# A change to a kernel

A Trainium2 kernel in raw Bass. Each change is traced through the code before it is run; then its result is given, and at the end why.

## The inputs

The reference program's inputs, by name, type and shape:

~~~text
x: float32 [50000, 128]
src: int32 [50000]
dst: int32 [50000]
L0_gnn_coeffs_t: float32 [3]
L0_gnn_lin_weight: float32 [3, 128, 128]
L0_gnn_lin_bias: float32 [3, 128]
L0_gnn_att_src: float32 [3, 1, 4, 32]
L0_gnn_att_dst: float32 [3, 1, 4, 32]
L1_gnn_W1: float32 [256, 128]
L1_gnn_b1: float32 [128]
L1_gnn_W2: float32 [128, 1]
L1_gnn_b2: float32 [1]
L1_gnn_Wl: float32 [128, 128]
L1_gnn_bl: float32 [128]
~~~

## The kernel

This version passes the check below. Parts that the changes do not touch are left out, as marked.

~~~python
import concourse.bass as bass
from concourse import mybir
from contextlib import ExitStack
F32 = mybir.dt.float32
I32 = mybir.dt.int32
ALU = mybir.AluOpType
ACT = mybir.ActivationFunctionType
AX = mybir.AxisListType
P = 128
N = 50000
E = 50000
D = 128
HEADS = 4
CH = D // HEADS
SLICES = 3
EPS = 1e-5
SLOPE = 0.2
BIG = 1e38
EC = 14
T = 2 * EC * -(-E // (P * 2 * EC))
ECHUNKS = T // EC
SLOTS = EC + 1
SRC_BUFS = 4
PAD_DST = P * T - 1
SKIP = 1 << 17
LAST_FULL = (P - 1) * T
REST = E - LAST_FULL
NC = 10
NB = 6
NB_OUT = 10
NCHUNKS = N // (P * NC)
TAIL = N - NCHUNKS * P * NC
NGROUP = 3
NGROUPS = -(-NC // NGROUP)
assert SRC_BUFS == 4 and ECHUNKS % SRC_BUFS == 0 and NGROUPS == 4
assert 0 < T - NCHUNKS * NC <= NGROUP
XT = D + HEADS
XD = D + HEADS
HW = D + 2
# ... lines 40 to 45 stand in the diff
    eng.wait_ge(sem, value)
def wait_apart(eng, past, sem, value):
    wait_past(eng, sem, value)
    if not isinstance(value, int):
        eng.sem_inc(past, 1)
class Chunk:
    def __init__(self, c, buf, turn, parts=P, tiles=NC):
        self.c, self.buf, self.turn, self.parts, self.tiles = c, buf, turn, parts, tiles
    def rows(self, table, cols):
        if self.parts == P:
            part = table[bass.ds(self.c * (P * NC), P * NC), cols]
        else:
            part = table[NCHUNKS * P * NC:N, cols]
        return part.rearrange("(p j) f -> p j f", p=self.parts)
    def group(self, g):
        return self.c * NGROUPS + g, g % 2, g * NGROUP, min(NGROUP, self.tiles - g * NGROUP)
    def groups(self):
        return -(-self.tiles // NGROUP)
def uses(buf, buffers):
    return len(range(buf, NCHUNKS + 1, buffers))
def node_chunks(eng, body, lead, buffers):
    def at(c):
        if 0 <= c < NCHUNKS:
            return Chunk(c, c % buffers, c // buffers)
        return Chunk(c, c % buffers, c // buffers, parts=TAIL, tiles=1) if c == NCHUNKS else None
    turns = (NCHUNKS - lead) // buffers
    for c in range(-lead, buffers):
        body(*(at(c + i) for i in range(lead + 1)))
    with eng.Fori(1, turns) as k:
        for h in range(buffers):
            body(*(Chunk(buffers * k + (h + i), (h + i) % buffers, k + (h + i) // buffers) for i in range(lead + 1)))
    for c in range(buffers * turns, NCHUNKS + 1):
        body(*(at(c + i) for i in range(lead + 1)))
LAG = 3
assert ((NCHUNKS - 2) // NB * NB + 2 - LAG + NB) * NC <= T + 2 * EC
# ... lines 81 to 128 left out
    def sb(self, name, shape, dt=F32):
        return self.ctx.enter_context(self.nc.sbuf_tensor(name, shape, dt))
# ... lines 131 to 137 left out
class Const:
    def __init__(self, m):
        self.ident = m.sb("ident", [P, P])
        self.ones = m.sb("ones", [P, P])
        self.before = m.sb("before", [P, P])
# ... lines 143 to 159 left out
        self.pool_past = m.sem("pool_past")
        self.sp_past = m.sem("sp_past")
        self.trash = m.sb("trash", [P, 1])
# ... lines 163 to 171 left out
class First:
# ... lines 173 to 181 left out
    def pick(self, pool, k, by_src, c, b):
        wait_apart(pool, k.pool_past, self.ready, c + 1)
        for j in range(EC):
            pool.indirect_dma_start(self.rows[b][:, j, :], None, by_src[:, :],
                                    bass.IndirectOffsetOnAxis(self.at[b][:, j:j + 1], 0)).then_inc(self.picked[b], 16)
class Joint:
    W = D + HEADS
    def __init__(self, m):
# ... lines 190 to 194 left out
        self.same = [m.sb(f"j_same{i}", [P, 2, P]) for i in range(2)]
# ... lines 196 to 199 left out
        self.cnt = m.sb("j_cnt", [P, 2])
# ... lines 201 to 203 left out
    def keys(self, v, k, e, link):
# ... lines 205 to 209 left out
        link(v.tensor_tensor(flat[:, 0:1], first, last, op=ALU.is_equal))
        v.tensor_tensor(flat[:, 1:2], flat[:, 0:1], k.trash[:, :], op=ALU.mult)
# ... lines 212 to 215 left out
    def matches(self, v, k, key_rows, link):
        key, flat, cnt, far, edge0 = self.key, self.flat, self.cnt, self.far, self.edge0
        for i in range(2):
            link(v.tensor_scalar(self.same[i][:, :, :], key_rows, key[:, i:i + 1], None, op0=ALU.is_equal))
        for i in range(2):
            v.tensor_scalar(self.pen[i][:, :, :], self.same[i][:, :, :], -1.0, BIG, op0=ALU.add, op1=ALU.mult)
        v.tensor_reduce(cnt[:, 1:2], self.same[1][:, 0, :], AX.X, ALU.max)
        link(v.tensor_tensor(self.scrap[:, :], self.same[0][:, 0, :], k.upto[:, :], op=ALU.mult))
        v.tensor_scalar(edge0[:, :], k.trash[:, :], float(1 - N), float(T), op0=ALU.add, op1=ALU.mult)
        link(v.tensor_reduce(cnt[:, 0:1], self.scrap[:, :], AX.X, ALU.add))
        v.tensor_scalar(flat[:, 3:4], cnt[:, 1:2], -1.0, 1.0, op0=ALU.mult, op1=ALU.add)
        v.tensor_tensor(edge0[:, :], edge0[:, :], self.head_len[:, :], op=ALU.subtract)
        link(v.tensor_scalar(flat[:, 0:1], cnt[:, 0:1], 1.0, None, op0=ALU.is_equal))
        link(v.tensor_tensor(flat[:, 1:2], flat[:, 3:4], flat[:, 2:3], op=ALU.mult))
        for i in range(2):
            ins = v.scalar_tensor_tensor(out=far[:, i:i + 1], in0=key[:, i:i + 1], scalar=-float(SKIP), in1=flat[:, i:i + 1],
                                         op0=ALU.add, op1=ALU.mult)
        link(v.scalar_tensor_tensor(out=edge0[:, :], in0=edge0[:, :], scalar=-float(SKIP), in1=flat[:, 2:3],
                                    op0=ALU.add, op1=ALU.mult))
        for i in range(2):
            v.tensor_scalar(self.put[i][:, :], far[:, i:i + 1], float(SKIP), None, op0=ALU.add)
        link(v.tensor_scalar(self.h_put[:, :], edge0[:, :], float(SKIP), None, op0=ALU.add))
# ... lines 238 to 250 left out
def opening(nc, m, k, e, src, dst, flag, coeffs, lin_weight, lin_bias, att_src, att_dst, w1, b1, w2, b2, wl, bl):
    ahead = m.sb("ahead", [P, 1], I32)
# ... lines 253 to 261 left out
    with nc.Block(no_gpsimd_drain=True) as block:
        @block.sync
        def _(sp):
            wait_apart(sp, k.sp_past, blank, 1)
# ... lines 266 to 269 left out
            with nc.allow_non_contiguous_dma(reason="the last edge of every row, once"):
                sp.dma_start(ahead[1:EVEN + 1, :], rows(dst)[0:EVEN, T - 1:T]).then_inc(dst_in, 16)
                sp.dma_start(ahead[EVEN + 1:P, :], rows(dst)[EVEN:P - 1, T - 1:T]).then_inc(dst_in, 16)
# ... lines 273 to 276 left out
            wait_apart(sp, k.sp_past, src_in, 48)
        @block.scalar
        def _(act):
# ... lines 280 to 297 left out
        def _(pool):
            wait_apart(pool, k.pool_past, k.filled, 1)
            nc.gpsimd.affine_select(out=k.ident[:, :], in_=k.ones[:, :], pattern=[[-1, P]], compare_op=ALU.is_equal,
                                    fill=0.0, base=0, channel_multiplier=1).then_inc(k.drawn, 1)
            nc.gpsimd.affine_select(out=k.before[:, :], in_=k.ones[:, :], pattern=[[1, P]], compare_op=ALU.is_gt,
                                    fill=0.0, base=0, channel_multiplier=-1).then_inc(k.drawn, 1)
            nc.gpsimd.affine_select(out=k.upto[:, :], in_=k.ones[:, :], pattern=[[-1, P]], compare_op=ALU.is_ge,
                                    fill=0.0, base=0, channel_multiplier=1).then_inc(k.drawn, 1)
            nc.gpsimd.iota(k.trash[:, :], pattern=[[0, 1]], base=N, channel_multiplier=1,
                           allow_small_or_imprecise_dtypes=True).then_inc(k.drawn, 1)
            wait_apart(pool, k.pool_past, k.drawn, 4)
        @block.vector
        def _(v):
# ... lines 311 to 313 left out
            v.memset(ahead[0:1, :], 0).then_inc(blank, 1)
            v.memset(k.ones[:, :], 1.0).then_inc(k.filled, 1)
            v.memset(k.eps[:, :], EPS).then_inc(k.filled, 1)
            v.wait_ge(dst_in, 16 * 5)
            v.tensor_copy(ahead_f[:, :], ahead[:, :])
# ... lines 319 to 323 left out
            v.tensor_reduce(fall[:, :], falls[:, :], AX.X, ALU.max).then_inc(step, 1)
# ... lines 325 to 329 left out
        def _(pe):
            pe.wait_ge(step, 3)
            pe.matmul(ps_f[0:1, 0:1], fall[:, :], k.ones[:, 0:1], start=True, stop=True).then_inc(counted, 1)
def edges_sorted(nc, m, k, e, flag, by_low, by_dst):
# ... lines 334 to 351 left out
    with nc.Block(no_gpsimd_drain=True) as block:
        @block.gpsimd
        def _(pool):
            with pool.If(pool.value_load(flag[0:1, 0:1], min_val=0, max_val=P) != 0):
                nc.gpsimd.iota(number_i[:, :], pattern=[[1, RADIX]], base=0, channel_multiplier=0).then_inc(numbered, 1)
                for n, radix, table in passes:
                    with pool.Fori(0, T) as t:
                        wait_apart(pool, k.pool_past, ready, n * T + t + 1)
                        pool.indirect_dma_start(table[:, :], bass.IndirectOffsetOnAxis(at_i[:, 0:1], 0), pair[:, :],
                                                None).then_inc(sent, 16)
                        wait_apart(pool, k.pool_past, sent, 16 * (n * T + t + 1))
                        pool.sem_inc(taken, 1)
        @block.sync
        def _(sp):
            with sp.If(sp.value_load(flag[0:1, 0:1], min_val=0, max_val=P) != 0):
                for n, radix, table in passes:
                    wait_apart(sp, k.sp_past, taken, (n + 1) * T)
                    sp.dma_start(pairs[:, :, :], table.rearrange("(p t) two -> p t two", t=T)).then_inc(back, 16)
                    wait_apart(sp, k.sp_past, back, 16 * (n + 1))
        @block.tensor
        def _(pe):
            with pe.If(pe.value_load(flag[0:1, 0:1], min_val=0, max_val=P) != 0):
                for n, radix, table in passes:
                    pe.wait_ge(counted, n + 1)
                    pe.matmul(ps_c[:, 0:radix], k.ones[:, :], count[:, 0:radix], start=True, stop=True)
# ... lines 377 to 379 left out
        def _(v):
            with v.If(v.value_load(flag[0:1, 0:1], min_val=0, max_val=P) != 0):
# ... lines 382 to 390 left out
                for n, radix, table in passes:
# ... lines 392 to 399 left out
                    with v.Fori(0, T) as t:
                        v.scalar_tensor_tensor(out=count[:, 0:radix], in0=number[:, 0:radix],
                                               scalar=bucket[:, bass.ds(t, 1)], in1=count[:, 0:radix],
                                               op0=ALU.is_equal, op1=ALU.add).then_inc(step, 1)
# ... lines 404 to 413 left out
                    with v.Fori(0, T) as t:
                        v.scalar_tensor_tensor(out=scrap[:, 0:radix], in0=number[:, 0:radix],
                                               scalar=bucket[:, bass.ds(t, 1)], in1=place[:, 0:radix],
                                               op0=ALU.is_equal, op1=ALU.mult, accum_out=at[:, :]).then_inc(step, 1)
                        v.scalar_tensor_tensor(out=place[:, 0:radix], in0=number[:, 0:radix],
                                               scalar=bucket[:, bass.ds(t, 1)], in1=place[:, 0:radix],
                                               op0=ALU.is_equal, op1=ALU.add).then_inc(step, 1)
                        v.wait_ge(step, 2 * t + (base + 2))
                        v.tensor_copy(at_i[:, :], at[:, :])
                        v.tensor_copy(pair[:, :], pairs[:, bass.ds(t, 1), :].rearrange("p one two -> p (one two)")).then_inc(ready, 1)
# ... lines 424 to 430 left out
def k_ones(k, n):
    return k.ones[:, 0:1].to_broadcast([P, n])
def norm_stats(v, x, stats, parts, tiles):
    for j in tiles:
        ins = v.bn_stats(stats[0:parts, j, :], x(j))
# ... lines 436 to 447 left out
def nodes_in(nc, m, k, e, first, joint, x, by_src, by_dst, pairs, spent):
# ... lines 449 to 498 left out
    with nc.Block(no_gpsimd_drain=True) as block:
        @block.sync
        def _(sp):
            def body(now, _1, _2, _3, _4, coming):
                if now and now.node:
                    ch = now.node
                    part = (slice(0, ch.parts), slice(0, ch.tiles))
                    wait_apart(sp, k.sp_past, mul_kept, ch.c * NGROUPS + ch.groups())
                    sp.dma_start(ch.rows(by_src, slice(0, XT)), src_rows[ch.buf][part]).then_inc(src_stored[ch.buf], 16)
                    sp.dma_start(ch.rows(pairs, slice(0, PAIR)), pair_rows[ch.buf][part]).then_inc(stored[ch.buf], 16)
                if now and now.edge:
                    ch = now.edge
                    wait_apart(sp, k.sp_past, e_kept, ch.c + 1)
                    sp.dma_start(by_dst[:, bass.ds(ch.c * NC, columns(ch)), :],
                                 dst_rows[ch.buf][:, 0:columns(ch), :]).then_inc(e_stored[ch.buf], 16)
                if coming and coming.node:
                    ch = coming.node
                    wait_apart(sp, k.sp_past, src_stored[ch.buf], 16 * ch.turn)
                    wait_apart(sp, k.sp_past, stored[ch.buf], 16 * ch.turn)
# ... lines 518 to 521 left out
            for h in range(-(-EC // NC)):
                wait_apart(sp, k.sp_past, e_stored[h], 16)
            sp.dma_start(first.dst[0][:, :, :], by_dst[:, 0:EC, :]).then_inc(first.streamed[0], 16)
            for h in range(NB):
                wait_apart(sp, k.sp_past, stored[h], 16 * uses(h, NB))
                wait_apart(sp, k.sp_past, e_stored[h], 16 * uses(h, NB))
        @block.gpsimd
        def _(pool):
            def body(_0, _1, _2, _3, coming):
                if coming:
                    wait_apart(pool, k.pool_past, indexed, coming.c + 1)
                    wait_apart(pool, k.pool_past, e_stored[coming.buf], 16 * coming.turn)
# ... lines 534 to 538 left out
            for h in range(NB):
                wait_apart(pool, k.pool_past, src_stored[h], 16 * uses(h, NB))
            first.pick(pool, k, by_src, 0, 0)
        @block.vector
        def _(v):
            def weights():
# ... lines 545 to 561 left out
                v.tensor_scalar(bias_wide[:, :], k.ones[:, :], cols[:, 0:1], None, op0=ALU.mult).then_inc(spread, 1)
# ... lines 563 to 567 left out
            def marks():
# ... lines 569 to 580 left out
                v.tensor_scalar(in_head[:, :], e.dst_f[:, :], e.dst_f[:, 0:1], None, op0=ALU.is_equal)
                link(v.tensor_scalar(in_tail[:, :], e.dst_f[:, :], e.dst_f[:, T - 1:T], None, op0=ALU.is_equal))
                v.tensor_scalar(e.reset[:, :], starts[:, :], -BIG, None, op0=ALU.mult)
                v.tensor_scalar(e.go_on_rev[:, ::-1], e.last[:, :], -1.0, 1.0, op0=ALU.mult, op1=ALU.add)
                v.tensor_reduce(joint.head_len[:, :], in_head[:, :], AX.X, ALU.add)
# ... lines 586 to 589 left out
                link(v.scalar_tensor_tensor(out=work[:, :], in0=e.dst_f[:, :], scalar=-float(SKIP), in1=work[:, :],
                                            op0=ALU.add, op1=ALU.mult))
                v.tensor_scalar(e.put[:, :], work[:, :], float(SKIP), None, op0=ALU.add)
                link(v.tensor_scalar(starts[:, :], e.dst_f[:, :], float(N), float(N + P - 1), op0=ALU.is_ge, op1=ALU.mult))
                v.tensor_tensor(e.key_rev[:, 0:T][:, ::-1], starts[:, :], src_f[:, :], op=ALU.max)
                link(v.tensor_scalar(e.pick_rev[:, 0:T][:, ::-1], src_f[:, :], 2.0, 1.0, op0=ALU.mult, op1=ALU.add))
                joint.keys(v, k, e, link)
# ... lines 597 to 651 left out
            def keep(ch, g):
# ... lines 653 to 657 left out
                if g == 0:
                    v.wait_ge(biased, ch.c + 1)
                    v.tensor_copy(pair_rows[ch.buf][0:p, 0:ch.tiles, D:HW],
                                  small[ch.buf][0:p, 6:8, 0:ch.tiles].rearrange("p two j -> p j two"))
# ... lines 662 to 689 left out
            v.tensor_scalar(e.dst_pick[:, 0:T], e.dst_f[:, :], float(N - 1), None, op0=ALU.min).then_inc(limited, 1)
# ... lines 691 to 702 left out
        def _(act):
            def turn(slot, g):
# ... lines 705 to 712 left out
                if edge and g < edge.groups():
                    q, b, _, _ = edge.group(g)
# ... lines 715 to 719 left out
            def norm(slot, g):
                node, edge, s = slot.node, slot.edge, small[slot.buf]
                if node and g < node.groups():
                    p = node.parts
                    q, b, j0, n = node.group(g)
                    for j in range(j0, j0 + n):
# ... lines 726 to 728 left out
                if edge and g < edge.groups():
                    j0, n = edge_group(edge, g)
                    for j in range(j0, j0 + n):
# ... lines 732 to 752 left out
        def _(pe):
# ... lines 754 to 756 left out
            def turn_over(slot, g):
# ... lines 758 to 766 left out
                if edge and g < edge.groups():
                    q, b, _, _ = edge.group(g)
# ... lines 769 to 774 left out
            def multiply(slot, g):
# ... lines 776 to 785 left out
                if edge and g < edge.groups():
                    q, b, _, _ = edge.group(g)
# ... lines 788 to 812 left out
def attention(nc, m, k, e, first, spent, x, by_src, by_dst, pairs, h_rev, sums, joint):
    TG = 4
    tgroups = [(j, min(TG, EC - j)) for j in range(0, EC, TG)]
    NT = len(tgroups)
    assert NT % 2 == 0
# ... lines 818 to 839 left out
    turned = [m.sb(f"at_turned{i}", [P, TG, P]) for i in range(2)]
    blank = m.sb("blank", [P, EC, AGG])
# ... lines 842 to 883 left out
    with nc.Block(no_gpsimd_drain=True) as block:
        @block.gpsimd
        def _(pool):
# ... lines 887 to 890 left out
            def pick(c, b):
                first.pick(pool, k, by_src, c, b)
            def put_rows(c, b):
                for j in range(EC):
                    if j % TG == 0:
                        wait_apart(pool, k.pool_past, rows_done, NT * c + j // TG + 1)
                    pool.indirect_dma_start(pairs[:, :], bass.IndirectOffsetOnAxis(put_at[b][:, j:j + 1], 0),
                                            out_rows[b][:, j, :], None, bounds_check=N - 1,
                                            oob_is_err=False).then_inc(put[b], 16)
            LEAD = SRC_BUFS - 1
            for c in range(1, LEAD):
                pick(c, c)
            with pool.Fori(0, ECHUNKS // SRC_BUFS - 1) as t:
                for h in range(SRC_BUFS):
                    put_rows(SRC_BUFS * t + h, h % 2)
                    pick(SRC_BUFS * t + (h + LEAD), (h + LEAD) % SRC_BUFS)
            for c in range(ECHUNKS - SRC_BUFS, ECHUNKS):
# ... lines 908 to 910 left out
                if c + LEAD < ECHUNKS:
                    pick(c + LEAD, (c + LEAD) % SRC_BUFS)
            wait_apart(pool, k.pool_past, j_ready, 1)
            for i in range(2):
                pool.indirect_dma_start(pairs[:, :], bass.IndirectOffsetOnAxis(joint.put[i][:, 0:1], 0), j_rows[i][:, :], None,
                                        bounds_check=N - 1, oob_is_err=False).then_inc(j_out, 16)
            for b in range(2):
                wait_apart(pool, k.pool_past, h_out[b], 16 * (ECHUNKS // 2))
            pool.indirect_dma_start(h_rev.rearrange("p t f -> (p t) f"), bass.IndirectOffsetOnAxis(joint.h_put[:, 0:1], 0),
                                    j_h[1][:, :], None, bounds_check=P * T - 1, oob_is_err=False).then_inc(j_out, 16)
            for b in range(2):
                wait_apart(pool, k.pool_past, put[b], PUTS * (ECHUNKS // 2))
            wait_apart(pool, k.pool_past, j_out, 48)
        @block.sync
        def _(sp):
            def chunk(c, b, turn, b4, turn4):
                if not (isinstance(c, int) and c < 2):
                    wait_apart(sp, k.sp_past, ready, c + (SRC_BUFS - 1))
# ... lines 929 to 931 left out
                else:
                    wait_apart(sp, k.sp_past, cleared, 1)
                wait_apart(sp, k.sp_past, picked[b4], PICKS * (turn4 + 1))
                sp.dma_start(sums[bass.ds(c * (P * EC), P * EC), :].rearrange("(p j) f -> p (j f)", p=P),
                             blank[:, :, :].rearrange("p j f -> p (j f)")).then_inc(zeroed, 16)
            def store_h(c, b):
                wait_apart(sp, k.sp_past, norm_done, NT * (c + 1))
# ... lines 939 to 943 left out
            sp.dma_start(sums[P * T:P * T + P, :], blank[:, 0, :]).then_inc(zeroed, 16)
            wait_apart(sp, k.sp_past, zeroed, 16 * (ECHUNKS + 1))
            for b in range(2):
                wait_apart(sp, k.sp_past, h_out[b], 16 * (ECHUNKS // 2))
            wait_apart(sp, k.sp_past, j_h_kept, 2)
            sp.dma_start(h_rev[:, 0:1, :].rearrange("p one f -> p (one f)"), j_h[0][:, :]).then_inc(j_tails_out, 16)
            wait_apart(sp, k.sp_past, j_tails_out, 16)
        @block.vector
        def _(v):
# ... lines 953 to 962 left out
            def chunk(c, b, turn, b4, turn4):
# ... lines 964 to 1023 left out
                wait_past(v, norm_done, NT * c)
# ... lines 1025 to 1038 left out
                v.tensor_reduce(caught_sum[:, :], caught[:, :, :], AX.X, ALU.add)
                v.tensor_reduce(few_sum[:, :, :], few[:, :, :, :], AX.X, ALU.add).then_inc(step, 1)
                at(13)
                v.wait_ge(scaled, c + 1)
                v.tensor_copy(out[:, :, D:HW], s[:, 6:8, :].rearrange("p two j -> p j two"))
                head = joint.head
                v.tensor_tensor(head[:, 0:D], head[:, 0:D], caught_sum[:, :], op=ALU.add)
                v.tensor_tensor(head[:, D:D + 2 * HEADS], head[:, D:D + 2 * HEADS],
                                few_sum[:, :, :].rearrange("p two h -> p (two h)"), op=ALU.add).then_inc(step, 1)
                for g, (j, n) in enumerate(tgroups):
                    v.wait_ge(mul_done, NT * c + g + 1)
# ... lines 1050 to 1062 left out
            for i in range(2):
# ... lines 1064 to 1066 left out
                link(v.tensor_reduce(j_top[i][:, :], j_cand[:, :, :], AX.X, ALU.max))
# ... lines 1068 to 1113 left out
        def _(act):
            one = k.ones[:, 0:1].to_broadcast([P, EC])
# ... lines 1116 to 1118 left out
            def chunk(c, b, turn):
# ... lines 1120 to 1130 left out
                wait_past(act, turn_done, NT * (c - 1))
                for j0, n in tgroups:
                    for j in range(j0, j0 + n):
# ... lines 1134 to 1136 left out
                for g, (j, n) in enumerate(tgroups):
                    act.wait_ge(turn_done, NT * c + g + 1)
                    wait_past(act, mul_done, NT * c + g - 1)
# ... lines 1140 to 1151 left out
        def _(pe):
            def chunk(c, b, turn):
                def turn_over(g):
                    j, n = tgroups[g]
                    pe.wait_ge(norm_done, NT * c + g + 1)
                    wait_past(pe, turn_kept, NT * c + g)
# ... lines 1158 to 1161 left out
                for g, (j, n) in enumerate(tgroups):
                    if g + 1 < NT:
                        turn_over(g + 1)
                    pe.wait_ge(turn_kept, NT * c + g + 1)
                    wait_past(pe, rows_done, NT * c + g - 1)
                    for i in range(n):
                        ins = pe.matmul(ps_p[g % 2][:, i * D:(i + 1) * D], turned[g % 2][:, i, :], k.w1_src[:, :], start=True, stop=True)
                    ins.then_inc(mul_done, 1)
            edge_chunks(pe, chunk)
            pe.wait_ge(set_up, 2)
            for hd in range(HEADS):
                for i in range(2):
                    ins = pe.transpose(j_m[:, (2 * hd + i) * P:(2 * hd + i + 1) * P],
                                       j_part[i][:, D + hd:D + hd + 1].to_broadcast([P, P]), k.ident[:, :])
            ins.then_inc(j_peaks, 1)
            pe.wait_ge(j_stage, 2)
            for i in range(2):
                for j in range(2):
                    ins = pe.matmul(j_s[:, i * W:(i + 1) * W], joint.same[j][:, i, :], j_scaled[:, j, :], start=(j == 0), stop=(j == 1))
            ins.then_inc(j_summed, 1)
            pe.wait_ge(turn_kept, NT * ECHUNKS)
            for i in range(2):
                pe.wait_ge(j_h_kept, 2)
                pe.transpose(ps_t[:, i * P:(i + 1) * P], j_h[i][:, :], k.ident[:, :]).then_inc(j_muls, 1)
            pe.wait_ge(j_stage, 5)
            for i in range(2):
                pe.matmul(ps_t[:, 256 + i * D:256 + (i + 1) * D], j_ht[i][:, :], k.w1_src[:, :], start=True, stop=True).then_inc(j_muls, 1)
def messages(nc, m, k, e, ahead, pairs, h_rev, sums):
    TG = 4
    tgroups = [(j, min(TG, EC - j)) for j in range(0, EC, TG)]
    NT = len(tgroups)
    VG = 3
    vgroups = [(j, min(VG, EC - j)) for j in range(0, EC, VG)]
    NV = len(vgroups)
    h_in = [m.sb(f"me_h{i}", [P, EC, D]) for i in range(2)]
    prod = [m.sb(f"me_prod{i}", [P, EC, HW]) for i in range(2)]
    out = [m.sb(f"me_out{i}", [P, EC, AGG]) for i in range(2)]
    at_in = [m.sb(f"me_at{i}", [P, EC], I32) for i in range(2)]
    at_out = [m.sb(f"me_to{i}", [P, EC], I32) for i in range(2)]
    keys = [m.sb(f"me_keys{i}", [P, EC]) for i in range(2)]
    ends = m.sb("me_ends", [P, D, SLOTS])
# ... lines 1203 to 1211 stand in the diff
    less = m.sb("me_less", [P, EC])
    to_f = m.sb("me_to_f", [P, EC])
    logit = m.sb("me_logit", [P, EC])
    msg = m.sb("me_msg", [P, EC, AGG])
    ps_t = m.ps("me_ps_t")
    ps_q = [m.ps(f"me_ps_q{i}") for i in range(2)]
    ps_r = m.ps("me_ps_r")
    ps_v = [m.ps(f"me_ps_v{i}") for i in range(2)]
    held = m.ps("me_held", 2)
    HF = D // 2
    keep = held[:, 0:HF * SLOTS].rearrange("p (f j) -> p f j", f=HF)
    mask = held[:, HF * SLOTS:HF * SLOTS + EC]
    assert HF * SLOTS + EC <= 2 * 512
    landed = m.sems("me_landed", 2)
    picked = m.sems("me_picked", 2)
    added = m.sem("me_added")
    ready, set_up, ends_in, keep_in, scanned = (m.sem("me_indices"), m.sem("me_set_up"), m.sem("me_ends_in"),
                                                m.sem("me_keep_in"), m.sem("me_scanned"))
    turn_done, turn_kept, q_done, q_kept, r_done, r_kept = (m.sem("me_turn_done"), m.sem("me_turn_kept"), m.sem("me_q_done"),
                                                            m.sem("me_q_kept"), m.sem("me_r_done"), m.sem("me_r_kept"))
    step, dotted, masked, msg_done, to_done, v_done, v_kept, free = (
        m.sem("me_step"), m.sem("me_dotted"), m.sem("me_masked"), m.sem("me_msg_done"), m.sem("me_to_done"),
        m.sem("me_v_done"), m.sem("me_v_kept"), m.sem("me_out_free"))
    STEPS = 4 + NT
    halves = pairs.rearrange("n (two f) -> (n two) f", two=2)
    PIECES = 7
    LATE = 8
# ... lines 1239 to 1245 stand in the diff
        with eng.Fori(1, ECHUNKS // 2 - 1) as k:
            body(2 * k, 0, k)
            body(2 * k + 1, 1, k)
        body(ECHUNKS - 2, 0, ECHUNKS // 2 - 1)
        body(ECHUNKS - 1, 1, ECHUNKS // 2 - 1, after=False)
    with nc.Block(no_gpsimd_drain=True) as block:
        @block.gpsimd
        def _(pool):
# ... lines 1254 to 1263 stand in the diff
                if ahead:
                    wait_apart(pool, k.pool_past, ready, c + 3)
# ... lines 1266 to 1276 stand in the diff
                    pick(b, j)
            chunk(0, 0)
            chunk(1, 1)
            with pool.Fori(1, ECHUNKS // 2 - 1) as t:
                chunk(2 * t, 0)
                chunk(2 * t + 1, 1)
            chunk(ECHUNKS - 2, 0, ahead=False)
            chunk(ECHUNKS - 1, 1, ahead=False)
            wait_apart(pool, k.pool_past, added, 16 * EC * ECHUNKS)
        @block.sync
        def _(sp):
            def chunk(c, b, paced=True, fetches=()):
                wait_apart(sp, k.sp_past, ends_in, c - 1)
                for i in range(PIECES):
                    if paced:
                        wait_apart(sp, k.sp_past, added, 16 * (EC * (c - PACE) + 2 * i - LEAD))
                    js = slice(i * (EC // PIECES), (i + 1) * (EC // PIECES))
                    sp.dma_start(h_in[b][:, js, :], h_rev[:, bass.ds(c * EC + i * (EC // PIECES), EC // PIECES), :]).then_inc(landed[b], 16)
                    if i < len(fetches):
                        ahead.fetch(sp, pairs, fetches[i])
            for c in range(PACE + 1):
                chunk(c, c % 2, paced=False)
            with sp.Fori((PACE + 1) // 2, (ECHUNKS - LATE) // 2) as t:
                chunk(2 * t, 0)
                chunk(2 * t + 1, 1)
            for i in range(LATE):
                c = ECHUNKS - LATE + i
                chunk(c, c % 2, fetches=range(FETCHES * i // LATE, FETCHES * (i + 1) // LATE))
        @block.vector
        def _(v):
            def indices(c, b):
                v.tensor_copy(keys[b][:, :], e.key_rev[:, bass.ds(c * EC, EC)])
                v.tensor_copy(at_in[b][:, :], e.pick_rev[:, bass.ds(c * EC, EC)]).then_inc(ready, 1)
            def match(c, b):
                for g, (j0, n) in enumerate(tgroups):
                    v.wait_ge(r_done, NT * c + g + 1)
                    if g == 0:
                        wait_past(v, v_done, NV * (c - 1))
                    for i in range(n):
# ... lines 1316 to 1336 stand in the diff
            def chunk(c, b, turn, after=True):
                base = c * STEPS
                def at(n):
                    v.wait_ge(step, base + n)
                wait_past(v, scanned, c)
                v.wait_ge(ends_in, c + 1)
                v.tensor_copy(ends[:, :, 0:1], xn[1 - b][:, :, EC:SLOTS]).then_inc(step, 1)
                v.wait_ge(keep_in, c + 1)
                at(1)
                for fs in (slice(0, HF), slice(HF, D)):
                    ins = v.tensor_tensor_scan(xn[b][:, fs, :].rearrange("p f j -> p (f j)"), held[:, 0:HF * SLOTS],
# ... lines 1348 to 1354 stand in the diff
                at(3)
                v.tensor_tensor(to_f[:, :], once[:, :], less[:, :], op=ALU.mult).then_inc(step, 1)
                opening = isinstance(c, int) and c == 0
                if after and not opening:
                    match(c + 1, 1 - b)
                at(4)
                if not (isinstance(c, int) and c < 2):
                    v.wait_ge(added, 16 * EC * (c - 1))
                v.tensor_tensor(at_out[b][:, :], to_f[:, :], spill[:, :], op=ALU.add).then_inc(to_done, 1)
                v.wait_ge(picked[b], 16 * EC * (turn + 1))
                z = prod[b]
                for g, (j, n) in enumerate(tgroups):
                    js = slice(j, j + n)
                    v.wait_ge(q_done, NT * c + g + 1)
                    v.tensor_tensor(z[:, js, 0:D], z[:, js, 0:D], ps_q[g % 2][:, 0:n * D].rearrange("p (j f) -> p j f", j=n),
                                    op=ALU.add).then_inc(q_kept, 1)
                    v.wait_ge(q_kept, NT * c + g + 1)
                    v.scalar_tensor_tensor(out=z[:, js, 0:D], in0=z[:, js, 0:D], scalar=0.0,
                                           in1=k.w2[:, :].unsqueeze(1).to_broadcast([P, n, D]), op0=ALU.max,
                                           op1=ALU.mult).then_inc(step, 1)
                at(4 + NT)
                v.tensor_reduce(logit[:, :], z[:, :, 0:D], AX.X, ALU.add).then_inc(dotted, 1)
                v.wait_ge(dotted, c + 1)
                indices(c + 2, b)
                v.wait_ge(masked, c + 1)
                wait_past(v, v_done, NV * c)
                v.tensor_scalar(msg[:, :, D], mask, 2.0, None, op0=ALU.mult)
                v.tensor_tensor(msg[:, :, 0:D], xn[b][:, :, 1:SLOTS].rearrange("p f j -> p j f"),
                                mask.unsqueeze(2).to_broadcast([P, EC, D]), op=ALU.mult).then_inc(msg_done, 1)
                if opening:
                    match(c + 1, 1 - b)
            chunks_but_last(v, chunk)
        @block.scalar
        def _(act):
            def spread(c, b, turn):
# ... lines 1390 to 1396 left out
            def chunk(c, b, turn, after=True):
                for g, (j, n) in enumerate(tgroups):
                    act.wait_ge(turn_done, NT * c + g + 1)
                    wait_past(act, q_done, NT * c + g - 1)
# ... lines 1401 to 1407 left out
                if not (isinstance(c, int) and c < 2):
                    act.wait_ge(added, 16 * EC * (c - 1))
                for g, (j, n) in enumerate(vgroups):
                    q = NV * c + g
                    act.wait_ge(v_done, q + 1)
                    act.activation(out[b][:, j:j + n, :], ps_v[(NV * b + g) % 2][:, 0:n * AGG].rearrange("p (j f) -> p j f", j=n),
                                   ACT.Copy).then_inc(v_kept, 1)
            chunks_but_last(act, chunk)
        @block.tensor
        def _(pe):
            def rows_of_keys(c, b):
                pe.wait_ge(ready, c + 1)
                for g, (j, n) in enumerate(tgroups):
                    wait_past(pe, r_kept, NT * c + g)
                    for i in range(n):
                        ins = pe.transpose(ps_r[:, i * P:(i + 1) * P], keys[b][:, j + i:j + i + 1].to_broadcast([P, P]),
                                           k.ident[:, :])
                    ins.then_inc(r_done, 1)
            rows_of_keys(0, 0)
            def chunk(c, b, turn, after=True):
                opening = isinstance(c, int) and c == 0
                def turn_over(g):
                    j, n = tgroups[g]
                    wait_past(pe, turn_kept, NT * c + g)
                    for i in range(n):
                        ins = pe.transpose(ps_t[:, i * P:(i + 1) * P], xn[b][:, :, 1 + j + i], k.ident[:, :])
                    ins.then_inc(turn_done, 1)
                pe.wait_ge(scanned, c + 1)
                turn_over(0)
                for g, (j, n) in enumerate(tgroups):
                    if g + 1 < NT:
                        turn_over(g + 1)
                    pe.wait_ge(turn_kept, NT * c + g + 1)
                    wait_past(pe, q_kept, NT * c + g - 1)
                    for i in range(n):
                        ins = pe.matmul(ps_q[g % 2][:, i * D:(i + 1) * D], turned[g % 2][:, i, :], k.w1_dst[:, :], start=True, stop=True)
                    ins.then_inc(q_done, 1)
                    if g == 1 and after and not opening:
                        rows_of_keys(c + 1, 1 - b)
                pe.wait_ge(msg_done, c + 1)
                for g, (j, n) in enumerate(vgroups):
                    q = NV * c + g
# ... lines 1450 to 1459 stand in the diff
            chunks_but_last(pe, chunk)
def nodes_out(nc, m, k, ahead, pairs, sums, out):
    x1, x_in = ahead.x1, ahead.x_in
    total = [m.sb(f"no_total{i}", [P, NC, AGG]) for i in range(NB_OUT)]
    mixed = [m.sb(f"no_mixed{i}", [P, NC, D]) for i in range(NB_OUT)]
    turned = [m.sb(f"no_turned{i}", [P, NGROUP, P]) for i in range(2)]
    small = [m.sb(f"no_small{i}", [P, 6, NC]) for i in range(NB_OUT)]
    ps_t = [m.ps(f"no_ps_t{i}") for i in range(2)]
    ps_y = [m.ps(f"no_ps_y{i}") for i in range(2)]
    sum_in = m.sems("no_sum_landed", NB_OUT)
    stored = m.sems("no_stored", NB_OUT)
    biased, norm_done = m.sem("no_biased"), m.sem("no_norm_done")
    step, mixed_done, turn_done, turn_kept, mul_done, y_done, res_done = (
        m.sem("no_step"), m.sem("no_mixed_done"), m.sem("no_turn_done"), m.sem("no_turn_kept"),
        m.sem("no_mul_done"), m.sem("no_y_done"), m.sem("no_res_done"))
    with nc.Block(no_gpsimd_drain=True) as block:
        @block.sync
        def _(sp):
            def body(now, *ahead):
                coming = ahead[-1]
                if coming:
                    p, n = coming.parts, coming.tiles
                    wait_apart(sp, k.sp_past, stored[coming.buf], 16 * coming.turn)
                    sp.dma_start(total[coming.buf][0:p, 0:n, :], coming.rows(sums, slice(0, AGG))).then_inc(sum_in[coming.buf], 16)
                    if not (isinstance(coming.c, int) and coming.c < NB_OUT):
                        sp.dma_start(x1[coming.buf][0:p, 0:n, :], coming.rows(pairs, slice(0, HW))).then_inc(x_in[coming.buf], 16)
                if now:
                    wait_apart(sp, k.sp_past, res_done, now.c + 1)
                    sp.dma_start(now.rows(out, slice(0, D)), x1[now.buf][0:now.parts, 0:now.tiles, 0:D]).then_inc(stored[now.buf], 16)
            node_chunks(sp, body, lead=NB_OUT - 2, buffers=NB_OUT)
            for h in range(NB_OUT):
                wait_apart(sp, k.sp_past, stored[h], 16 * uses(h, NB_OUT))
        @block.vector
        def _(v):
            def mix(ch, g):
                p, s = ch.parts, small[ch.buf]
                q, b, j0, n = ch.group(g)
                for j in range(j0, j0 + n):
# ... lines 1498 to 1512 left out
            def scales(ch, part):
                p, n, s, a, x = ch.parts, ch.tiles, small[ch.buf], total[ch.buf], x1[ch.buf]
                if part == 0:
# ... lines 1516 to 1518 left out
                    v.scalar_tensor_tensor(out=s[0:p, 4:6, 0:n], in0=a[0:p, 0:n, D + 1].unsqueeze(1).to_broadcast([p, 2, n]),
                                           scalar=0.5, in1=x[0:p, 0:n, D:HW].rearrange("p j two -> p two j"),
# ... lines 1521 to 1537 left out
        def _(act):
# ... lines 1539 to 1545 left out
            def norm(ch, g):
                p, s = ch.parts, small[ch.buf]
                q, b, j0, n = ch.group(g)
                for j in range(j0, j0 + n):
# ... lines 1550 to 1562 left out
            node_chunks(act, body, lead=2, buffers=NB_OUT)
        @block.tensor
        def _(pe):
            def multiply(ch, g):
                p = ch.parts
                q, b, j, n = ch.group(g)
                pe.wait_ge(turn_kept, q + 1)
                wait_past(pe, y_done, q - 1)
                for i in range(n):
                    y = ps_y[b][0:p, i * D:(i + 1) * D]
                    ins = pe.matmul(y, turned[b][:, i, 0:p], k.wl[:, :], start=True, stop=True)
                ins.then_inc(mul_done, 1)
            def turn_over(ch, g):
                p = ch.parts
                q, b, j, n = ch.group(g)
                pe.wait_ge(mixed_done, q + 1)
                wait_past(pe, turn_kept, q - 1)
                for i in range(n):
                    ins = pe.transpose(ps_t[b][:, i * P:i * P + p], mixed[ch.buf][0:p, j + i, :], k.ident[0:p, 0:p])
                ins.then_inc(turn_done, 1)
            def body(now, next_):
                if not now:
                    turn_over(next_, 0)
                    return
                for g in range(now.groups()):
                    if g + 1 < now.groups():
                        turn_over(now, g + 1)
                    elif next_:
                        turn_over(next_, 0)
                    multiply(now, g)
            node_chunks(pe, body, lead=1, buffers=NB_OUT)
def program(nc, x, src, dst, coeffs, lin_weight, lin_bias, att_src, att_dst, w1, b1, w2, b2, wl, bl, out):
    def scratch(name, shape, dt=F32):
        return nc.dram_tensor(name, shape, dt, kind="Internal").ap()
    by_src = scratch("by_src", [N, XT])
# ... lines 1598 to 1604 stand in the diff
        k = Const(shared)
        e = Edges(shared)
        flag = shared.sb("unsorted", [1, 1], I32)
        joint = Joint(shared)
        early, middle_sems = ExitStack(), ExitStack()
        def run(part, *args, sem_ctx=outer):
            with ExitStack() as ctx:
                m = Mem(nc, ctx, sem_ctx)
                part(nc, m, k, *args)
                return m.taken
        spent = run(opening, e, src, dst, flag, coeffs, lin_weight, lin_bias, att_src, att_dst, w1, b1, w2, b2, wl, bl, sem_ctx=early)
        spent += run(edges_sorted, e, flag, by_low, by_key, sem_ctx=early)
        with ExitStack() as middle:
            first = First(Mem(nc, middle, outer))
            spent = run(nodes_in, e, first, joint, x, by_src, by_dst, pairs, spent, sem_ctx=middle_sems)
            early.close()
            run(attention, e, first, spent, x, by_src, by_dst, pairs, h_rev, sums, joint)
        middle_sems.close()
        with ExitStack() as late:
            ahead = Ahead(Mem(nc, late))
            run(messages, e, ahead, pairs, h_rev, sums)
            run(nodes_out, ahead, pairs, sums, out)
_INS = ['x', 'src', 'dst', 'L0_gnn_coeffs_t', 'L0_gnn_lin_weight', 'L0_gnn_lin_bias', 'L0_gnn_att_src', 'L0_gnn_att_dst',
        'L1_gnn_W1', 'L1_gnn_b1', 'L1_gnn_W2', 'L1_gnn_b2', 'L1_gnn_Wl', 'L1_gnn_bl']
def kernel(**inputs):
    import numpy as _np
    import concourse.bacc as _bacc
    from concourse import mybir as _mybir
    from concourse.bass_utils import run_bass_kernel_spmd as _run
    nc = _bacc.Bacc("TRN2", target_bir_lowering=False, num_devices=1)
    arrays, args = {}, []
    for name in _INS:
        a = _np.ascontiguousarray(inputs[name])
        arrays[f"in_{name}_dram"] = a
        args.append(nc.dram_tensor(f"in_{name}_dram", a.shape, _mybir.dt.from_np(a.dtype), kind="ExternalInput").ap())
    out = nc.dram_tensor("out_0_dram", (N, D), _mybir.dt.float32, kind="ExternalOutput").ap()
# ... lines 1641 to 1643 left out
~~~

## The check

Each version is built for the chip and then run in the instruction-level simulator with its race detector on. The run must end, and the outputs must be finite and agree with the reference within bounds. A version can fail by a data race, a semaphore race, a deadlock, NaN or inf, wrong values, a read of memory that it has not written, or a refusal by the build. The simulator fills memory that was never written with NaN and refuses most reads of bytes that still belong to an earlier tile.

## Change 1, to the kernel above

~~~diff
--- before.py
+++ after.py
@@ -40,6 +40,7 @@
 PAIR = 2 * HW
 AGG = D + 2
 RADIX = max(P, T)
+SPILL = 3 * P
 def wait_past(eng, sem, value):
     if isinstance(value, int) and value <= 0:
         return
@@ -1203,9 +1204,13 @@
     xn = [m.sb(f"me_xn{i}", [P, D, SLOTS]) for i in range(2)]
     turned = [m.sb(f"me_turned{i}", [P, TG, P]) for i in range(2)]
     same = [m.sb(f"me_same{i}", [P, EC, P]) for i in range(2)]
-    cross = [m.sb(f"me_cross{i}", [P, EC // 2, P]) for i in range(2)]
-    cnt = [m.sb(f"me_cnt{i}", [P, EC]) for i in range(2)]
-    cross_cnt = [m.sb(f"me_cross_cnt{i}", [P, EC]) for i in range(2)]
+    pair_at = {}
+    for j0, n in tgroups:
+        for i in range(1, n):
+            for a in range(i):
+                pair_at[j0 + a, j0 + i] = len(pair_at)
+    cross = [m.sb(f"me_cross{i}", [P, len(pair_at), P]) for i in range(2)]
+    cnt = [m.sb(f"me_cnt{i}", [P, TG, EC]) for i in range(2)]
     all_cnt = m.sb("me_all_cnt", [P, EC])
     spill = m.sb("me_spill", [P, EC])
     once = m.sb("me_once", [P, EC])
@@ -1239,7 +1244,7 @@
     FETCHES = NB_OUT * Ahead.PIECES
     PACE = 3
     LEAD = 4
-    assert NT % 2 == 0 and TG % 2 == 0 and EC % 2 == 0 and N + 2 * P <= P * T + P
+    assert NT % 2 == 0 and TG % 2 == 0 and EC % 2 == 0 and N + TG * P <= P * T + SPILL
     def chunks_but_last(eng, body):
         body(0, 0, 0)
         body(1, 1, 0)
@@ -1254,10 +1259,10 @@
             def pick(b, j):
                 pool.indirect_dma_start(prod[b][:, j, :], None, halves[:, :],
                                         bass.IndirectOffsetOnAxis(at_in[b][:, j:j + 1], 0)).then_inc(picked[b], 16)
-            def add_two(c, b, j):
-                wait_apart(pool, k.pool_past, v_kept, NV * c + (j + 1) // VG + 1)
+            def add_group(c, b, j, n):
+                wait_apart(pool, k.pool_past, v_kept, NV * c + (j + n - 1) // VG + 1)
                 wait_apart(pool, k.pool_past, added, 16 * (EC * c + j))
-                for i in (j, j + 1):
+                for i in range(j, j + n):
                     pool.indirect_dma_start(sums[:, :], bass.IndirectOffsetOnAxis(at_out[b][:, i:i + 1], 0),
                                             out[b][:, i, :], None, compute_op=ALU.add).then_inc(added, 16)
             def chunk(c, b, ahead=True):
@@ -1266,11 +1271,11 @@
                     pick(b, 0)
                     pick(b, 1)
                 wait_apart(pool, k.pool_past, to_done, c + 1)
-                for j in range(0, EC, 2):
-                    add_two(c, b, j)
-                    if ahead and j + 2 < EC:
-                        pick(b, j + 2)
-                        pick(b, j + 3)
+                for j, n in tgroups:
+                    add_group(c, b, j, n)
+                    if ahead:
+                        for i in range(j + 2, min(j + 2 + n, EC)):
+                            pick(b, i)
             for b in range(2):
                 wait_apart(pool, k.pool_past, ready, b + 1)
                 for j in range(EC):
@@ -1316,21 +1321,22 @@
                         j = j0 + i
                         v.scalar_tensor_tensor(out=same[b][:, j, :], in0=ps_r[:, i * P:(i + 1) * P],
                                                scalar=keys[b][:, j:j + 1], in1=k.upto[:, :],
-                                               op0=ALU.is_equal, op1=ALU.mult, accum_out=cnt[b][:, j:j + 1])
-                    for i in range(1, n, 2):
+                                               op0=ALU.is_equal, op1=ALU.mult, accum_out=cnt[b][:, TG - 1, j:j + 1])
+                    for i in range(1, n):
                         j = j0 + i
-                        ins = v.scalar_tensor_tensor(out=cross[b][:, j // 2, :], in0=ps_r[:, (i - 1) * P:i * P],
-                                                     scalar=keys[b][:, j:j + 1], in1=k.ones[:, :],
-                                                     op0=ALU.is_equal, op1=ALU.mult, accum_out=cross_cnt[b][:, j:j + 1])
+                        for a in range(i):
+                            ins = v.scalar_tensor_tensor(out=cross[b][:, pair_at[j0 + a, j], :], in0=ps_r[:, a * P:(a + 1) * P],
+                                                         scalar=keys[b][:, j:j + 1], in1=k.ones[:, :],
+                                                         op0=ALU.is_equal, op1=ALU.mult, accum_out=cnt[b][:, a, j:j + 1])
                     ins.then_inc(r_kept, 1)
             for b in range(2):
                 indices(b, b)
             v.memset(keep[:, :, 0:1], 0.0)
             v.memset(xn[1][:, :, EC:SLOTS], 0.0)
             for b in range(2):
-                v.memset(cross_cnt[b][:, :], 0.0)
+                v.memset(cnt[b][:, :, :], 0.0)
             for j in range(EC):
-                v.tensor_scalar(spill[:, j:j + 1], k.trash[:, :], float(P * (j % 2)), None, op0=ALU.add)
+                v.tensor_scalar(spill[:, j:j + 1], k.trash[:, :], float(P * (j % TG)), None, op0=ALU.add)
             v.memset(msg[:, :, D + 1:AGG], -0.5).then_inc(set_up, 1)
             v.wait_ge(set_up, 1)
             match(0, 0)
@@ -1348,7 +1354,7 @@
                                                ends[:, fs, :].rearrange("p f j -> p (f j)"), 0.0, op0=ALU.mult, op1=ALU.add)
                 ins.then_inc(scanned, 1)
                 v.wait_ge(r_kept, NT * (c + 1))
-                v.tensor_tensor(all_cnt[:, :], cnt[b][:, :], cross_cnt[b][:, :], op=ALU.add)
+                v.tensor_reduce(all_cnt[:, :], cnt[b][:, :, :].rearrange("p a j -> p j a"), AX.X, ALU.add)
                 v.tensor_tensor(less[:, :], keys[b][:, :], spill[:, :], op=ALU.subtract).then_inc(step, 1)
                 at(2)
                 v.tensor_scalar(once[:, :], all_cnt[:, :], 1.0, None, op0=ALU.is_equal).then_inc(step, 1)
@@ -1450,10 +1456,10 @@
                     wait_past(pe, v_kept, q - 1)
                     for i in range(n):
                         into = ps_v[(NV * b + g) % 2][:, i * AGG:(i + 1) * AGG]
-                        two = (j + i) % 2 == 0
-                        ins = pe.matmul(into, same[b][:, j + i, :], msg[:, j + i, :], start=True, stop=not two)
-                        if two:
-                            ins = pe.matmul(into, cross[b][:, (j + i) // 2, :], msg[:, j + i + 1, :], start=False, stop=True)
+                        later = [a for a in range(j + i + 1, EC) if (j + i, a) in pair_at]
+                        ins = pe.matmul(into, same[b][:, j + i, :], msg[:, j + i, :], start=True, stop=not later)
+                        for a in later:
+                            ins = pe.matmul(into, cross[b][:, pair_at[j + i, a], :], msg[:, a, :], start=False, stop=a == later[-1])
                     ins.then_inc(v_done, 1)
                 if opening:
                     rows_of_keys(c + 1, 1 - b)
@@ -1598,7 +1604,7 @@
     by_dst = scratch("by_dst", [P, T, XD])
     pairs = scratch("node_pairs", [N, PAIR])
     h_rev = scratch("h_rev", [P, T, D])
-    sums = scratch("sums", [P * T + P, AGG])
+    sums = scratch("sums", [P * T + SPILL, AGG])
     by_low, by_key = (scratch(name, [P * T, 2], I32) for name in ("edges_by_low", "edges_by_dst"))
     with ExitStack() as outer:
         shared = Mem(nc, outer)
~~~

### Trace

1. Hunks in order.
 - `SPILL = 3 * P` is 384, a new constant.
 - `cross` becomes one [P, 128] block per pair of columns of a tgroup, found through `pair_at`. `cnt` becomes [P, TG, EC], and `cross_cnt` goes.
 - The assert now compares `N + TG * P` with `P * T + SPILL`.
 - `add_two` becomes `add_group`, with up to four scatter-adds into `sums` per wait, all on semaphore `added`.
 - The picks are spread over four trips instead of seven.
 - `match` writes `cnt[b][:, TG - 1, j]` and `cnt[b][:, a, j]`. `spill` uses `j % TG`. The memset covers the whole of `cnt`.
 - `all_cnt` is now a reduce over the a axis.
 - On the tensor engine, a column's matmuls into `ps_v` now include up to three accumulating ones.
 - The DRAM tensor `sums` grows from P*T + P to P*T + SPILL rows.

2. Constants. P*2*EC = 3584 and ceil(50000/3584) = 14, so T = 392, ECHUNKS = 28 and P*T = 50176. The old `sums` had 50304 rows; the new one has 50560. The assert reads 50512 <= 50560 and holds. `tgroups` is (0,4), (4,4), (8,4), (12,2), so NT = 4. `vgroups` gives NV = 5. The pairs number 6+6+6+1 = 19.

3. Space. `cross` grows from 2*7*512 = 7168 to 2*19*512 = 19456 bytes per partition. The `cnt` buffers grow from 224 to 448 bytes in all. The large buffers of `messages` now add up to about 112 KB; `Ahead`, `Edges`, `Const` and `Joint` are partly left out, so the total cannot be formed.

4. Does `match` compute the right counts? `same` of column j counts rows up to and including the own one through `k.upto`, into slot TG-1 = 3. For i = 1..3 and a < i, slot a receives the matches with column j0+a. Slot a is at most 2, so slot 3 is never overwritten by a cross count. Column j0 has only slot 3, and its slots 0..2 stay zero from `v.memset(cnt[b][:, :, :], 0.0)`, which `v.wait_ge(set_up, 1)` orders before `match(0, 0)`. In the group (12,2) only pair (12,13) is written. Every slot the reduce reads has been written.

5. Ordering around `all_cnt`. `v.wait_ge(r_kept, NT * (c + 1))` precedes the reduce. The increment sits on the last cross instruction of each group, and n is at least 2 everywhere, so `ins` is defined. The consumer `once` follows `at(2)`, on the step increment of the `less` instruction behind the reduce. The new reduce sits in the slot that the add held, before the same increment. Its operands are SBUF float32 with one input, which is legal.

6. The matmuls. For column 0, `later` is [1, 2, 3]: `same` with start, then three with start=False, and stop on the last. Column 1 then starts in the same bank. The Trainium skill says a starting matmul clears the written bits of the whole bank in the quadrants it writes, but not the data; column 0's group is already closed, so its sum survives. Column 3 has an empty `later` and stops at once. A vgroup of 3 columns crosses tgroup borders, but `pair_at` is keyed by absolute columns, so column 2 takes only column 3. The `msg` columns are all complete at `pe.wait_ge(msg_done, c + 1)`. Reuse of `cross` is held by `wait_past(v, v_done, NV * (c - 1))`. This part closes.

7. Picks. In the first trip columns 0 and 1 are picked before the adds. Then j=0 picks 2..5, j=4 picks 6..9, j=8 picks 10..13 and j=12 picks range(14, 14), none. That makes 14, which matches `16 * EC * (turn + 1)`.

8. The `v_kept` wait: j=0 gives 3//3+1 = 2, j=4 gives 3, j=8 gives 4, j=12 gives 13//3+1 = 5 = NV. Each covers the last column of its group.

9. Are destinations unique inside a group of four concurrent adds? A key's first occurrence keeps its node row; the others go to N + p + 128*(j % 4), distinct over p and j in the group. The next group waits for `added` at 16*(EC*c + j). No two concurrent adds share a row.

10. Which rows does the spill reach, and who writes them first? The values run from 50000 to 50000+384+127 = 50511. A scatter with `compute_op=ALU.add` reads its destination. The zeroing in `attention` covers 28 chunks of 1792 rows, that is 0..50175, and `sp.dma_start(sums[P * T:P * T + P, :], blank[:, 0, :])`, rows 50176..50303. The wait `16 * (ECHUNKS + 1)` counts exactly those 29 transfers. Rows 50304..50559 get no printed write, and that line is not in the diff. Before the change, the highest spill row was 50255, inside the zeroed part.

11. Are those rows really reached? j % 4 = 2 passes 50303 for p >= 48, and j % 4 = 3 always. Padding supplies a sure case. LAST_FULL = 127*392 = 49784 and REST = 216, so partition 127 ends in 176 padded edges. `PAD_DST` is 50175, so `starts` holds N + P - 1 = 50127 there, and `key_rev` takes the maximum with the source, provided the pad source is no larger (the fill is left out). Reversed, they fill columns 0..175 of that partition. In chunk 0, group 0, all four columns of partition 127 then have key 50127: column 0 is counted once, columns 1..3 are not. Column 2 goes to 50383 and column 3 to 50511, both unzeroed. Ordinary repeated sources among 512 keys would add more.

12. So the first `add_group(0, 0, 0, 4)` already reads DRAM that nothing wrote, which the simulator holds as NaN. The sums there stay NaN, but `nodes_out` reads only rows below N, so the output values themselves would not carry it.

13. A second place is the pacing wait `16 * (EC * (c - PACE) + 2 * i - LEAD)` on the sync queue. With groups of two, every even count was a group border. Now the borders in a chunk are 0, 4, 8, 12. At c=4, i=0 the value is 16*10, in the middle of the adds 8..11, all in flight. The Trainium skill warns that increments of several DMAs sharing one semaphore can fill a count before any one has landed. The wait guards no data, since `ends_in` protects `h_in`, yet different increments can meet it, which a semaphore check may report. It comes later than the adds of group 0.

14. Weighing: the read of unwritten rows of `sums` is met first, in the first group of chunk 0, on every schedule. The ambiguous pacing wait follows. The expected failure is the accumulate reading memory never written; a report as NaN on the way, or as a semaphore race, is the alternative.

Verdict before the run: it reads memory that it has not written, or goes out of bounds (chance of passing: 6 in 100).

### Result

The version failed with a semaphore race.

~~~text
SemaphoreRace: SP (I-9435) waits for semaphore $231 me_added >= 160, which can be met by Pool (I-8827) (incremented it to 16), Pool (I-8830) (incremented it to 32), Pool (I-8833) (incremented it to 48), Pool (I-8836) (incremented it to 64), Pool (I-8853) (incremented it to 80), Pool (I-8856) (incremented it to 96), Pool (I-8859) (incremented it to 112), Pool (I-8862) (incremented it to 128), Pool (I-8879) (incremented it to 144), Pool (I-8882) (incremented it to 160) and also by Pool (I-8827) (incremented it to 16), Pool (I-8830) (incremented it to 32), Pool (I-8833) (incremented it to 48), Pool (I-8836) (incremented it to 64), Pool (I-8853) (incremented it to 80), Pool (I-8856) (incremented it to 96), Pool (I-8859) (incremented it to 112), Pool (I-8862) (incremented it to 128), Pool (I-8879) (incremented it to 144), Pool (I-8882) (incremented it to 160), Pool (I-8885) (incremented it to
~~~

## Trying a fix

Step 13 found it: the message's SP wait `me_added >= 160` is its 16*10, and Pool's ten counted increments run into I-8885, where the message is cut. The pacing wait needs only the border below. Step 10's unwritten rows of `sums` are mended too.

~~~diff
--- before.py
+++ after.py
@@ -943,5 +943,6 @@
             for sem in spent:
                 sp.sem_clear(sem)
-            sp.dma_start(sums[P * T:P * T + P, :], blank[:, 0, :]).then_inc(zeroed, 16)
+            sp.dma_start(sums[P * T:P * T + SPILL, :].rearrange("(p j) f -> p (j f)", p=P),
+                         blank[:, 0:SPILL // P, :].rearrange("p j f -> p (j f)")).then_inc(zeroed, 16)
             wait_apart(sp, k.sp_past, zeroed, 16 * (ECHUNKS + 1))
             for b in range(2):
@@ -1295,5 +1296,6 @@
                 for i in range(PIECES):
                     if paced:
-                        wait_apart(sp, k.sp_past, added, 16 * (EC * (c - PACE) + 2 * i - LEAD))
+                        turn, done = divmod(2 * i - LEAD, EC)
+                        wait_apart(sp, k.sp_past, added, 16 * (EC * (c - PACE + turn) + done // TG * TG))
                     js = slice(i * (EC // PIECES), (i + 1) * (EC // PIECES))
                     sp.dma_start(h_in[b][:, js, :], h_rev[:, bass.ds(c * EC + i * (EC // PIECES), EC // PIECES), :]).then_inc(landed[b], 16)
~~~

The seven waits now use offsets -6, -2, 0, 0, 4, 4, 8 from `EC * (c - PACE)`, all borders at which Pool itself waits before it issues more adds. Each value is at most the old one, so no deadlock arises, and `ends_in` still guards `h_in`. One transfer zeroes all 384 spill rows, so the count `ECHUNKS + 1` stays. The remaining risk is a fault in left-out lines or one that the race report hid. Chance of passing: 88 in 100.

The patched version passed the check.

The run confirms that waits at group borders, with the spill rows zeroed, pass; it was not run on a chip. The need of the zeroing for the check is unproven. The patch cures the ambiguous wait: four-add groups stay, and loads may start up to two adds earlier. The try says the "ten counted increments run into I-8885"; they end at I-8882, and I-8885 belongs to the "also by" set. The other printed waits on `added` already fall on borders.

## Why change 1 failed

A wait for a count must be met by one set of increments. An increment it did not count is safe when ordered after the wait, or after the increments the wait counted. Here adds 10 and 11 are ordered neither after SP's wait for ten nor after adds 8 and 9, which that wait counts. The Trainium skill's DMA page supports this: completion is not FIFO, and DMAs that share a semaphore can fill a count between them.

Before the change, `add_two` waited on `added` before each pair, so every even count was a border where all earlier adds had landed and no later one was issued.

As far as the printed code shows, the fault lay in the order of the semaphore alone. The wait paces the loads, and reuse of `h_in` has its own wait on `ends_in`, whose increments are in lines left out. An early pass should then move only timing (not run on a chip).

The trace in hindsight. Step 13 had the cause with the right numbers but softened it to "may report". Step 14 then ranked the unzeroed `sums` rows first, "on every schedule".

What step 14 and the verdict assumed is that an accumulating DMA into DRAM rows nobody zeroed is refused as a read of unwritten memory. The arithmetic of steps 10 and 11 agrees with the printed code, and by it those adds come before the first paced wait; still, the run reported the wait and not the rows. No printed run shows the check refusing them, and the patched version zeroes them, so it cannot settle the point. Step 12 itself noted that `nodes_out` reads only rows below N, which confines any NaN to scratch rows.

The printed code favoured the other finding: a wait at ten with adds 8 to 11 unordered in flight is ambiguous by arithmetic alone, whether or not it guards data.

To carry over. When the number of DMAs issued between two waits on one semaphore grows, recompute every other wait on that semaphore, pacing waits included, and check that every increment which a wait does not count is ordered after that wait or after the increments it counts. Here a value at which a group is complete meets this, because Pool itself waits there. A wait that guards no data is still held to this by the check.
